# A change to a kernel

A Trainium2 kernel in raw Bass. Each change is traced through the code before it is run; then its result is given, and at the end why.

## The inputs

From the reference program:

~~~python
kernel_name = 'mk_sandwich_d1_jaxref_r4_0ae248'
_drawn_inputs = setup_inputs
def setup_inputs(seed: int=0):
    np.random.seed(seed)
    _w = jnp.asarray
    def _L0_attn_setup():
        import jax, jax.numpy as jnp
        import numpy as np
        B, S, D = (4, 512, 256)
        H, K = (16, 64)
        EPS = 0.001
        key = jax.random.key(seed)
        ks = jax.random.split(key, 11)
        s = 0.02
        return {'x': jax.random.normal(ks[0], (B, S, D), jnp.float32), 'Wq': jax.random.normal(ks[1], (D, H, K), jnp.float32) * s, 'bq': jnp.zeros((H, K), jnp.float32), 'Wk': jax.random.normal(ks[2], (D, H, K), jnp.float32) * s, 'bk': jnp.zeros((H, K), jnp.float32), 'Wv': jax.random.normal(ks[3], (D, H, K), jnp.float32) * s, 'bv': jnp.zeros((H, K), jnp.float32), 'Wo': jax.random.normal(ks[4], (H, K, D), jnp.float32) * s, 'bo': jnp.zeros((D,), jnp.float32), 'gamma': jnp.ones((D,), jnp.float32), 'beta': jnp.zeros((D,), jnp.float32)}
    _L0_attn_in = _L0_attn_setup()
    def _L0_ffn_setup():
        import jax, jax.numpy as jnp
        import numpy as np
        DIM = 256
        HIDDEN = 768
        SCALE = 1.0 / 127.0
        def _dequant(w_int, dtype):
            return w_int.astype(dtype) * jnp.asarray(SCALE, dtype)
        key = jax.random.key(seed)
        k_x, k_g, k_u, k_d = jax.random.split(key, 4)
        x = jax.random.normal(k_x, (4, 512, DIM), dtype=jnp.float32)
        w_gate = jax.random.randint(k_g, (HIDDEN, DIM), -127, 128, dtype=jnp.int32)
        w_up = jax.random.randint(k_u, (HIDDEN, DIM), -127, 128, dtype=jnp.int32)
        w_down = jax.random.randint(k_d, (DIM, HIDDEN), -127, 128, dtype=jnp.int32)
        return {'x': x, 'w_gate': w_gate, 'w_up': w_up, 'w_down': w_down}
    _L0_ffn_in = _L0_ffn_setup()
    _d = {'L0_attn_x': _L0_attn_in['x'], 'L0_attn_Wq': _L0_attn_in['Wq'], 'L0_attn_bq': _L0_attn_in['bq'], 'L0_attn_Wk': _L0_attn_in['Wk'], 'L0_attn_bk': _L0_attn_in['bk'], 'L0_attn_Wv': _L0_attn_in['Wv'], 'L0_attn_bv': _L0_attn_in['bv'], 'L0_attn_Wo': _L0_attn_in['Wo'], 'L0_attn_bo': _L0_attn_in['bo'], 'L0_attn_gamma': _L0_attn_in['gamma'], 'L0_attn_beta': _L0_attn_in['beta'], 'L0_ffn_w_gate': _L0_ffn_in['w_gate'], 'L0_ffn_w_up': _L0_ffn_in['w_up'], 'L0_ffn_w_down': _L0_ffn_in['w_down']}
    _x0 = _d['L0_attn_x']
    _d['L0_attn_x'] = jax.random.normal(jax.random.fold_in(jax.random.key(seed), 1), (2, 2048, 256), dtype=_x0.dtype)
    del _x0
    return _d
def setup_inputs(seed=0):
    import zlib
    import numpy as np
    out = dict(_drawn_inputs(seed))
    spreads = {'L0_attn_bq': (0.0, 0.8),
     'L0_attn_bk': (0.0, 2.0),
     'L0_attn_bv': (0.0, 0.349),
     'L0_attn_bo': (0.0, 0.1),
     'L0_attn_gamma': (1.0, 0.2),
     'L0_attn_beta': (0.0, 0.1)}
    factors = {'L0_attn_Wq': 8.0, 'L0_attn_Wk': 8.0, 'L0_attn_Wv': 8.0}
    for name, (base, spread) in spreads.items():
        noise = np.random.default_rng([zlib.crc32(name.encode()), seed]).standard_normal(out[name].shape)
        drawn = base * np.exp(spread * noise) if base else spread * noise
        out[name] = jnp.asarray(drawn.astype(out[name].dtype))
    for name, factor in factors.items():
        out[name] = (out[name] * factor).astype(out[name].dtype)
    return out
~~~

## The kernel

This version passes the check below. Parts that the changes do not touch are left out, as marked.

~~~python
from contextlib import ExitStack
import concourse.bass as bass
from concourse import mybir
P = 128
ALU = mybir.AluOpType
ACT = mybir.ActivationFunctionType
F32 = mybir.dt.float32
F32R = mybir.dt.float32r
F16 = mybir.dt.float16
I32 = mybir.dt.int32
AX_X = mybir.AxisListType.X
EPS_LN = 1e-5
EPS_ATTN = 1e-3
BLK = 512
RING = 4
PROBS = 8
AHEAD = 6
LO_AHEAD = 3
P_SHIFT = 5.545177444479562
LO_SCALE = 2048.0
CHUNKS_AT = (3, 11)
def lo_on_dve(t):
    return t % 8 in (0, 2, 5)
# ... lines 24 to 34 stand in the diff
        ins.then_inc(step, 1)
        dve.wait_ge(step, value + n[0])
    for t in range(tiles):
        ins = nc.vector.bn_stats(stats[:, t], src[:, t])
    then(ins)
    nc.vector.memset(v[:, :], 0.0)
    for t in range(tiles):
        ins = nc.vector.bn_aggr(mv[:, t], stats[:, t])
    then(ins)
    then(nc.vector.tensor_scalar(v[:, :], mv[:, :, 1], eps, None, ALU.add))
    then(nc.vector.tensor_scalar(w[:, :].bitcast(I32), v[:, :].bitcast(I32), 1, None, ALU.logical_shift_right))
    then(nc.vector.tensor_scalar(y[:, :].bitcast(I32), w[:, :].bitcast(I32), -1.0, RSQRT_SEED, ALU.mult, ALU.add))
    for _ in range(3):
        then(nc.vector.tensor_tensor(w[:, :], y[:, :], y[:, :], ALU.mult))
        then(nc.vector.scalar_tensor_tensor(out=w[:, :], in0=w[:, :], scalar=-0.5, in1=v[:, :],
# ... lines 50 to 60 stand in the diff
    DT = D // P
    KT = S // P
    NB = S // BLK
    TB = BLK // P
    STEPS = NB * KT
    AUX = NB + STEPS
    PRO_AUX = 2 * NB + 2 * KT
    PRO = NB * DT + KT * 2
    VW = 2 * K + 1
    DVE_LO, POOL_LO = lo_counts(STEPS - 1)
    HH = H // 2
    with ExitStack() as ctx:
        sb = lambda n, s, d: ctx.enter_context(nc.sbuf_tensor(n, s, d))
        sem = lambda n: ctx.enter_context(nc.semaphore(n))
        ps_score = ctx.enter_context(nc.psum_tensor("ps_score", [P, RING, BLK], F32))
        ps_aux = ctx.enter_context(nc.psum_tensor("ps_aux", [P, 2, BLK], F32))
        ps_ctx = ctx.enter_context(nc.psum_tensor("ps_ctx", [P, 2, BLK], F32))
        qA = [sb(f"q_hilo{u}", [P, S], F32R) for u in range(2)]
        kA = [sb(f"k_hihi{u}", [P, S], F32R) for u in range(2)]
        qB = [sb(f"q_hi_max{u}", [K + 1, S], F32R) for u in range(2)]
        kB = [sb(f"k_lo_one{u}", [K + 1, S], F32R) for u in range(2)]
# ... lines 82 to 95 left out
        ident = sb("ident", [P, P], F32)
# ... lines 97 to 104 left out
        mv = sb("mv", [P, TB, 2], F32)
        small = (stats, mv, *(sb(f"norm{k}", [P, TB], F32) for k in range(3)))
# ... lines 107 to 166 left out
        def walk(eng, prologue, head):
            with eng.Fori(0, B) as b:
                prologue(b)
                with eng.Fori(0, HH - 1) as i:
                    g = eng.snap(b * H + i * 2)
                    n = 0
                    for u in range(2):
                        n = head(b, i * 2, g, u, False, n)
                g = eng.snap(b * H + (H - 2))
                n = 0
                for u in range(2):
                    n = head(b, H - 2, g, u, True, n)
        block = ctx.enter_context(nc.Block())
        @block.sync
        def _(sp):
            sp.sem_inc(slot_full, 16)
            for u in range(2):
                sp.sem_inc(max_row[u], 16)
                sp.sem_inc(ctx_out[u], 16)
                sp.sem_inc(v_kept[u], 16)
            sp.dma_start(ident[:, :], ident_in).then_inc(const_in, 16)
            sp.dma_start(bias[:, :], bqk).then_inc(const_in, 16)
            def load_w(hd, g):
                sp.wait_ge(w_split, g + 1)
                sp.dma_start(w_raw[:, :, :], wqk_src[bass.ds(hd, 1)]).then_inc(w_in, 16)
            def fill(u, g):
                sp.wait_ge(staged, (g + 1) * NB + 1)
                for dst, src in ((qA[u][0:K], hi_st[0:K]), (qA[u][K:P], lo_st[0:K]),
                                 (kA[u][0:K], hi_st[K:P]), (kA[u][K:P], hi_st[K:P]),
                                 (qB[u][0:K], hi_st[0:K]), (kB[u][0:K], lo_st[K:P])):
                    sp.dma_start(dst.bitcast(F32), src).then_inc(slot_full, 16)
            def load_v(b, hd, u):
                sp.dma_start(V[u][:, :, :], v_scratch[bass.ds(b, 1), bass.ds(hd, 1)]).then_inc(v_full[u], 16)
            def max_row_in(u, blk, n):
                sp.wait_ge(negm_ready, n + 1)
                dst = qB[u][K:K + 1, blk * BLK:(blk + 1) * BLK].rearrange("o (p t) -> o p t", t=TB)
                sp.dma_start(dst.bitcast(F32), negm[:, blk % 2, :].bitcast(F32)).then_inc(max_row[blk % 2], 16)
            def prologue(b):
# ... lines 205 to 214 left out
                sp.dma_start(bv_all, bv.rearrange("(o n) -> o n", o=1).to_broadcast([P, H * K])).then_inc(bv_in, 16)
                for k in range(KT * 2):
                    sp.wait_ge(v_ready, b * KT * 2 + k + 1)
                    sp.dma_start(v_dst[bass.ds(b, 1), k % 2, k // 2], v_new[:, k % 2]).then_inc(v_kept[k % 2], 16)
# ... lines 219 to 239 left out
            for u in range(2):
                sp.wait_ge(ctx_out[u], (B * H * NB // 2 + 1) * 16)
        @block.gpsimd
        def _(pool):
# ... lines 244 to 246 left out
            def head(b, i, g, u, last, n):
                for t in range(STEPS):
# ... lines 249 to 252 left out
                    nc.gpsimd.tensor_tensor(p_l[:, r], p_f[:, r], p_h[:, r], ALU.subtract).then_inc(lo_pool, 1)
# ... lines 254 to 256 left out
        def _(act):
            act.sem_inc(exp_done, RING)
            def prologue(b):
# ... lines 260 to 265 left out
                nc.scalar.activation(wvh_v, wv_raw, ACT.Copy).then_inc(wvh_ready, 1)
                for k in range(KT * 2):
# ... lines 268 to 270 left out
                    nc.scalar.activation(v_new[:, k % 2, :, 0:K], vf, ACT.Copy).then_inc(vh_ready, 1)
                    act.wait_ge(vd_ready, b * KT * 2 + k + 1)
                    nc.scalar.activation(v_new[:, k % 2, :, K + 1:VW], vf, ACT.Copy, scale=LO_SCALE).then_inc(v_ready, 1)
            def head(b, i, g, u, last, n):
                for t in range(STEPS):
                    r, bank = t % PROBS, t % RING
# ... lines 277 to 279 left out
                    nc.scalar.activation(p_h[:, r], ps_score[:, bank], ACT.Exp, scale=K ** -0.5).then_inc(exp_done, 1)
# ... lines 281 to 283 left out
        def _(dve):
            dve.sem_inc(pro_free, RING)
            dve.sem_inc(max_read, 2)
            dve.sem_inc(ctx_free, 1)
            dve.sem_inc(w_split, 1)
            dve.sem_inc(staged, 1)
            nc.vector.memset(v_new[:, :, :, K:K + 1], 1.0)
            dve.wait_ge(const_in, 32)
            def split_w(hd, g):
# ... lines 293 to 297 left out
                nc.vector.tensor_tensor(w_l[:, :, :], w_raw[:, :, :], w_h[:, :, :].bitcast(F32),
                                        ALU.subtract).then_inc(w_split, 1)
            def stage(g, chunk, n, bank):
# ... lines 301 to 306 left out
                nc.vector.tensor_scalar(hi_w[:, cols], ps_aux[:, bank], b_col, None, ALU.add).then_inc(hi_ready, 1)
# ... lines 308 to 311 left out
            def maximum(hd, blk, kt, n, m, bank):
                tt, ch = divmod(kt, NB)
                dve.wait_ge(aux_full, n + 1)
                nc.vector.reduce_max(mx[:, blk % 2, tt, ch:ch + 1], ps_aux[:, bank], AX_X).then_inc(max_read, 1)
                if kt == KT - 1:
# ... lines 317 to 320 left out
                    nc.vector.tensor_scalar(negm[:, blk % 2], mrow[:, blk % 2], -1.0, P_SHIFT * K ** 0.5,
                                            ALU.mult, ALU.add).then_inc(negm_ready, 1)
            def low(hd, t):
                if lo_on_dve(t):
                    r = t % PROBS
                    dve.wait_ge(exp_done, hd * STEPS + t + 1 + RING)
                    nc.vector.tensor_tensor(p_l[:, r], p_f[:, r], p_h[:, r], ALU.subtract).then_inc(lo_dve, 1)
            def evacuate(j, hd):
# ... lines 329 to 332 left out
                nc.vector.tensor_scalar(four(b_sum[:, :, :]), acc[:, :, :, K + 1:VW], 1.0 / LO_SCALE, None,
                                        ALU.mult).then_inc(ev_step, 1)
# ... lines 335 to 337 left out
                nc.vector.tensor_tensor(four(ctx_u[:, :, :]), acc[:, :, :, 0:K], four(b_sum[:, :, :]),
                                        ALU.add).then_inc(ctx_free, 1)
                dve.wait_ge(ctx_free, nb + 2)
                dve.wait_ge(ctx_out[j % 2], (hd * (NB // 2) + j // 2) * 16 + 16)
                nc.vector.tensor_tensor(ctx_n[:, j % 2], ctx_u[:, :, :],
                                        rden[:, :].unsqueeze(2).to_broadcast([P, TB, K]), ALU.mult)\
                    .then_inc(ctx_ready, 1)
            def prologue(b):
                g0 = dve.snap(b * H)
                a0 = dve.snap(g0 * AUX)
                dve.wait_ge(x_in, b * 64 + 64)
# ... lines 349 to 354 stand in the diff
                    cols = slice(gr * BLK, (gr + 1) * BLK)
                    nc.vector.tensor_tensor(xTl[:, c, cols], ps_score[:, k % RING], xTh[:, c, cols].bitcast(F32),
                                            ALU.subtract).then_inc(pro_free, 1)
                split_w(0, g0)
                for c in range(NB):
                    stage(g0, c, a0 + c, c % 2)
                dve.wait_ge(wvh_ready, b + 1)
                nc.vector.tensor_tensor(wvl_v, wv_raw, wvh_v.bitcast(F32), ALU.subtract).then_inc(wv_ready, 1)
                split_w(1, g0 + 1)
                dve.wait_ge(bv_in, b * 16 + 16)
                for k in range(KT * 2):
                    half = k % 2
# ... lines 367 to 370 left out
                    nc.vector.tensor_tensor(vf, ps_score[:, k % RING], bv_all[:, half * BLK:(half + 1) * BLK],
                                            ALU.add).then_inc(pro_free, 1)
                    dve.wait_ge(vh_ready, b * KT * 2 + k + 1)
                    vf3 = vf.rearrange("p (h k) -> p h k", k=K)
                    nc.vector.tensor_tensor(vf3, vf3, v_new[:, k % 2, :, 0:K],
                                            ALU.subtract).then_inc(vd_ready, 1)
# ... lines 377 to 409 left out
        def _(pe):
            pe.sem_inc(pv_done, PROBS)
# ... lines 412 to 416 left out
            def project(g, chunk, bank):
# ... lines 418 to 422 left out
                parts = [(w, t, c) for c in range(DT) for w, t in ((w_h, xTh), (w_l, xTh), (w_h, xTl))]
                for m, (w, t, c) in enumerate(parts):
                    mm = nc.tensor.matmul(ps_aux[:, bank], w[:, c], t[:, c, cols],
                                          start=(m == 0), stop=(m == len(parts) - 1))
                mm.then_inc(aux_full, 1)
# ... lines 428 to 445 left out
            def weigh(u, g, t):
# ... lines 447 to 457 left out
                for q in range(TB):
# ... lines 459 to 462 left out
                    mm = nc.tensor.matmul(acc[:, 0:K + 1], p_l[:, r, q * P:(q + 1) * P], vt[:, 0:K + 1],
                                          start=False, stop=(kt == KT - 1 and q % 2 == 1),
                                          skip_group_check=True)
                mm.then_inc(pv_done, 1)
            def prologue(b):
# ... lines 468 to 470 left out
                for k in range(NB * DT):
                    gr, c = divmod(k, DT)
                    pe.wait_ge(ln_step, (b * NB + gr + 1) * NORM)
                    pe.wait_ge(pro_free, b * PRO + k + 1)
                    xg = x_half[gr // 2][:, gr % 2]
                    for t in range(TB):
                        mm = nc.tensor.transpose(ps_score[:, k % RING, t * P:(t + 1) * P],
                                                 xg[:, t, c * P:(c + 1) * P], ident[:, :])
                    mm.then_inc(pro_full, 1)
# ... lines 480 to 483 left out
                for k in range(KT * 2):
                    tt, half = divmod(k, 2)
                    pe.wait_ge(pro_free, b * PRO + NB * DT + k + 1)
                    toks, cols = slice(tt * P, (tt + 1) * P), slice(half * BLK, (half + 1) * BLK)
                    parts = [(t, w, c) for c in range(DT)
                             for t, w in ((xTh, wvh_v), (xTh, wvl_v), (xTl, wvh_v))]
                    for m, (t, w, c) in enumerate(parts):
                        mm = nc.tensor.matmul(ps_score[:, k % RING], t[:, c, toks], w[:, c, cols],
                                              start=(m == 0), stop=(m == len(parts) - 1))
                    mm.then_inc(pro_full, 1)
# ... lines 494 to 501 left out
            def head(b, i, g, u, last, n):
# ... lines 503 to 505 left out
                for t in range(STEPS):
# ... lines 507 to 510 left out
                        else:
                            project(g + u + 2, a, n % 2)
                        n += 1
                    if t + AHEAD < STEPS:
                        score(u, g + u, t + AHEAD)
                    elif not (last and u == 1):
                        score(1 - u, g + u + 1, t + AHEAD - STEPS)
                    for k in {0: (), 1: (t - 1, t)}.get(kt, (t,)):
# ... lines 519 to 585 stand in the diff
        u_full = sem("u_full")
        h_ready = sem("h_ready")
        h_hi = sem("h_hi")
        h_lo = sem("h_lo")
        o_full = sem("o_full")
        o_read = sem("o_read")
        end_step = sem("end_step")
        res_ready = sem("res_ready")
        stored = [sem(f"stored{u}") for u in range(2)]
# ... lines 595 to 816 stand in the diff
    import concourse.bacc as bacc
    from concourse.bass_utils import run_bass_kernel_spmd
    a = lambda v: np.ascontiguousarray(v)
    D, H, K = L0_attn_Wq.shape
    arrays = {
        "x": a(L0_attn_x),
        "wqk": a(np.concatenate([L0_attn_Wq, L0_attn_Wk], axis=2)),
        "bqk": a(np.concatenate([L0_attn_bq, L0_attn_bk], axis=1).T),
        "Wv": a(np.reshape(L0_attn_Wv, (D, H * K))),
        "bv": a(np.reshape(L0_attn_bv, (H * K,))),
        "Wo": a(np.reshape(L0_attn_Wo, (H * K, D))),
        "bo": a(np.reshape(L0_attn_bo, (D // P, P)).T),
        "gamma": a(L0_attn_gamma),
        "beta": a(L0_attn_beta),
        "wgT": a(np.transpose(L0_ffn_w_gate)),
        "wuT": a(np.transpose(L0_ffn_w_up)),
        "wdT": a(np.transpose(L0_ffn_w_down)),
        "ident": np.eye(P, dtype=np.float32),
    }
    nc = bacc.Bacc("TRN2", target_bir_lowering=False, num_devices=1)
    args = [nc.dram_tensor(f"in_{n}", v.shape, mybir.dt.from_np(v.dtype), kind="ExternalInput").ap()
# ... lines 838 to 842 left out
~~~

## The check

Each version is built for the chip and then run in the instruction-level simulator with its race detector on. The run must end, and the outputs must be finite and agree with the reference within bounds. A version can fail by a data race, a semaphore race, a deadlock, NaN or inf, wrong values, a read of memory that it has not written, or a refusal by the build. The simulator fills memory that was never written with NaN and refuses most reads of bytes that still belong to an earlier tile. The race detector takes semaphore waits and drains, with what follows from them, as order. Queue order serves between TensorE's matmuls and transposes, except in the row-tile case below; on another engine it does not order a compute instruction's write after an earlier compute instruction's read, whatever the distance. It also counts as data races, when nothing orders them, two engines on one PSUM bank and 32-partition quadrant, reads included; two matmuls from different row tiles of one tiling mode into one bank and quadrant; and two Pool instructions in which different Q7 cores both read or both write the same 16 partitions, the cores being counted from each operand's start partition. A wait on an engine's compute instruction covers its earlier compute instructions. Most reads of SBUF or PSUM bytes last written under another tensor's name are refused, padding included.

## Change 1, to the kernel above

~~~diff
--- before.py
+++ after.py
@@ -24,11 +24,12 @@
 def lo_counts(t):
     dve = sum(lo_on_dve(k) for k in range(t + 1))
     return dve, t + 1 - dve
-NORM = 15
+ROOT = 14
+NORM = ROOT + 1
 RSQRT_SEED = float(0x5F3759DF)
-def norm(nc, dve, dst, src, eps, small, step, value):
+def root(nc, dve, src, eps, small, step, value):
     stats, mv, v, y, w = small
-    tiles = dst.shape[1]
+    tiles = src.shape[1]
     n = [0]
     def then(ins):
         n[0] += 1
@@ -50,11 +51,15 @@
                                             op0=ALU.mult, op1=ALU.mult))
         then(nc.vector.scalar_tensor_tensor(out=y[:, :], in0=w[:, :], scalar=1.5, in1=y[:, :],
                                             op0=ALU.add, op1=ALU.mult))
-    for t in range(tiles):
+    assert n[0] == ROOT
+def norm(nc, dve, dst, src, eps, small, step, value):
+    root(nc, dve, src, eps, small, step, value)
+    _, mv, _, y, _ = small
+    for t in range(dst.shape[1]):
         ins = nc.vector.tensor_scalar(dst[:, t], src[:, t], mv[:, t, 0:1], y[:, t:t + 1], ALU.subtract, ALU.mult)
-    then(ins)
-    assert n[0] == NORM
-def attention(nc, x, wqk, bqk, Wv, bv, ident_in, v_scratch, scratch):
+    ins.then_inc(step, 1)
+    dve.wait_ge(step, value + NORM)
+def attention(nc, x, wqk, bqk, Wv, bv, ident_in, v_scratch, scratch, x_mean, x_root):
     B, S, D = x.shape
     H = wqk.shape[1]
     K = wqk.shape[2] // 2
@@ -349,6 +354,8 @@
                 for k in range(NB):
                     xg = x_half[k // 2][:, k % 2]
                     norm(nc, dve, xg, xg, EPS_LN, small, ln_step, (b * NB + k) * NORM)
+                    nc.vector.tensor_copy(x_mean[:, bass.ds(b * NB + k, 1)], mv[:, :, 0].unsqueeze(1))
+                    nc.vector.tensor_copy(x_root[:, bass.ds(b * NB + k, 1)], small[3][:, :].unsqueeze(1))
                 for k in range(NB * DT):
                     gr, c = divmod(k, DT)
                     dve.wait_ge(xh_ready, b * NB * DT + k + 1)
@@ -519,67 +526,74 @@
                         weigh(u, g, k)
                 return n
             walk(pe, prologue, head)
-def feed_forward(nc, x, scratch, Wo, bo, gamma, beta, wgT, wuT, wdT, ident_in, out):
+def feed_forward(nc, x, scratch, Wo, bo, gamma, beta, wgT, wuT, wdT, ident_in, out, x_mean, x_root):
     B, S, D = x.shape
     HK = Wo.shape[0]
     F = wgT.shape[1]
     DT, CT, FT = D // P, HK // P, F // P
     TB = BLK // P
     G = B * S // BLK
-    NA = CT + 2
-    ND = DT + 2
-    NS = 4 * NORM + 2
-    assert DT == 2 and G % 2 == 0
+    FEED = CT + DT
+    TURN = FEED + 2 * DT
+    CHAIN = 3 * ROOT + 4
+    assert DT == 2 and TB == 4 and CT % 2 == 0 and FT % 2 == 0 and G % 2 == 0 and G >= 4
+    def turn_base(g):
+        if isinstance(g, int) and g == G - 1:
+            return 2 * FEED + (G - 2) * TURN + 2 * DT
+        return g * TURN + 2 * FEED
+    def feed_at(f):
+        return range(f * CT // FT, (f + 1) * CT // FT)
     with ExitStack() as ctx:
         sb = lambda n, s, d: ctx.enter_context(nc.sbuf_tensor(n, s, d))
         sem = lambda n: ctx.enter_context(nc.semaphore(n))
         bank = lambda n, k: ctx.enter_context(nc.psum_tensor(n, [P, k, BLK], F32))
-        ps_a = bank("ps_a", 2)
+        ps_t = bank("ps_t", 2)
         ps_y = bank("ps_y", 2)
-        ps_d = bank("ps_d", 2)
-        ps_gu = bank("ps_gu", 2)
+        ps_g = bank("ps_g", 2)
+        ps_u = bank("ps_u", 2)
         id2 = sb("id2", [P, P], F32)
         bo_c = sb("bo_c", [P, DT], F32)
         gam = sb("gam", [P, D], F32)
         bet = sb("bet", [P, D], F32)
-        raw = sb("raw", [P, DT * F], F32)
-        raw_i = sb("raw_i", [P, DT * F], I32)
+        raw = sb("raw", [P, DT * F], I32)
         wo = [sb(f"wo{m}", [P, CT, D], F32R) for m in "hl"]
         wg = [sb(f"wg{m}", [P, DT, F], F32R) for m in "hl"]
         wu = [sb(f"wu{m}", [P, DT, F], F32R) for m in "hl"]
         wd = [sb(f"wd{m}", [P, FT, D], F32R) for m in "hl"]
         c_in = sb("c_in", [P, TB, HK], F32)
-        x_t = sb("x_t", [P, TB, D], F32)
+        x_t = [sb(f"x_t{u}", [P, TB, D], F32) for u in range(2)]
         cT = [sb(f"cT{m}", [P, CT, BLK], F32R) for m in "hl"]
         yT = sb("yT", [P, DT, BLK], F32)
         xn = sb("xn", [P, TB, D], F32)
         z = sb("z", [P, TB, D], F32)
-        x1 = [sb(f"x1_{u}", [P, TB, D], F32) for u in range(2)]
+        late = sb("late", [P, 5, TB * D], F32)
+        tokens = lambda n: late[:, n].rearrange("p (t d) -> p t d", t=TB)
+        halves = lambda n: late[:, n].rearrange("p (c n) -> p c n", c=DT)
+        sg, hf, oT = halves(0), halves(1), halves(2)
+        o_tok = tokens(3)
+        x1 = [sb("x1_0", [P, TB, D], F32), tokens(4)]
         xn2 = sb("xn2", [P, TB, D], F32)
-        oT = sb("oT", [P, DT, BLK], F32)
         nT = [sb(f"nT{m}", [P, DT, BLK], F32R) for m in "hl"]
-        sg = sb("sg", [P, BLK], F32)
-        hf = sb("hf", [P, 2, BLK], F32)
         hT = [sb(f"hT{m}", [P, FT, BLK], F32R) for m in "hl"]
         st2 = sb("st2", [P, TB, 6], F32)
         mv2 = sb("mv2", [P, TB, 2], F32)
         small = (st2, mv2, *(sb(f"norm2_{k}", [P, TB], F32) for k in range(3)))
-        s_const = sem("s_const")
-        raw_in = sem("raw_in")
-        raw_f = sem("raw_f")
-        raw_hi = sem("raw_hi")
-        raw_done = sem("raw_done")
+        const_loaded = sem("const_loaded")
+        w_loaded = [sem(f"w_loaded{k}") for k in range(4)]
+        w_float = sem("w_float")
+        w_hi = sem("w_hi")
+        w_parts = sem("w_parts")
         c_loaded = sem("c_loaded")
-        x_loaded = sem("x_loaded")
-        a_full = sem("a_full")
-        a_free = sem("a_free")
+        x_loaded = [sem(f"x_loaded{u}") for u in range(2)]
+        x_used = sem("x_used")
+        centred = sem("centred")
+        xn_ready = sem("xn_ready")
+        t_full = sem("t_full")
+        t_free = sem("t_free")
         c_hi = sem("c_hi")
         y_full = sem("y_full")
         y_read = sem("y_read")
-        norm_step = sem("norm_step")
-        x_used = sem("x_used")
-        d_full = sem("d_full")
-        d_free = sem("d_free")
+        chain_step = sem("chain_step")
         n_hi = sem("n_hi")
         g_full = sem("g_full")
         silu_done = sem("silu_done")
@@ -595,222 +609,337 @@
         xv = x.rearrange("b (g t p) d -> (b g) p t d", p=P, t=TB)
         ov = out.rearrange("b (g t p) d -> (b g) p t d", p=P, t=TB)
         cv = scratch.rearrange("b (g t p) n -> (b g) p t n", p=P, t=TB)
-        weights = [(Wo.rearrange("(c p) n -> p c n", p=P), wo, False),
-                   (wgT.rearrange("(c p) n -> p c n", p=P), wg, True),
-                   (wuT.rearrange("(c p) n -> p c n", p=P), wu, True),
-                   (wdT.rearrange("(c p) n -> p c n", p=P), wd, True)]
-        def pieces():
-            for src, dst, ints in weights:
-                c, n = src.shape[1], src.shape[2]
-                k = max(1, DT * F // n)
-                for a in range(0, c, k):
-                    e = min(c, a + k)
-                    yield src[:, a:e], [d[:, a:e] for d in dst], ints, (e - a, n)
-        def walk(eng, before, after):
-            before(0, 0)
-            with eng.Fori(0, G // 2 - 1) as i:
-                g = eng.snap(i * 2)
-                before(g + 1, 1)
-                after(g, 0)
-                before(g + 2, 0)
-                after(g + 1, 1)
-            before(G - 1, 1)
-            after(G - 2, 0)
-            after(G - 1, 1)
+        flat = late[:, :, :].rearrange("p a n -> p (a n)")
+        cut = lambda a, c, n: flat[:, a:a + c * n].rearrange("p (c n) -> p c n", c=c)
+        stage_o = cut(0, CT, D)
+        stage_g = cut(CT * D, DT, F).bitcast(I32)
+        stage_d = cut(CT * D + DT * F, FT, D).bitcast(I32)
+        stage_u = raw[:, :].rearrange("p (c n) -> p c n", c=DT)
+        assert CT * D + 2 * DT * F <= 5 * TB * D
+        weights = [(Wo.rearrange("(c p) n -> p c n", p=P), stage_o, wo),
+                   (wgT.rearrange("(c p) n -> p c n", p=P), stage_g, wg),
+                   (wuT.rearrange("(c p) n -> p c n", p=P), stage_u, wu),
+                   (wdT.rearrange("(c p) n -> p c n", p=P), stage_d, wd)]
+        def walk(eng, feed, chain, turn, end):
+            feed(0, 0)
+            feed(1, 1)
+            chain(0, 0)
+            turn(0, 0, True, True, True)
+            with eng.Fori(0, (G - 4) // 2) as i:
+                g = eng.snap(i * 2 + 1)
+                turn(g, 1, False, True, True)
+                turn(g + 1, 0, False, True, True)
+            turn(G - 3, 1, False, True, True)
+            turn(G - 2, 0, False, False, True)
+            turn(G - 1, 1, False, False, False)
+            end(G - 1, 1)
+        nothing = lambda g, u: None
         block = ctx.enter_context(nc.Block())
         @block.sync
         def _(sp):
             row = lambda v: v.rearrange("(o n) -> o n", o=1).to_broadcast([P, D])
+            def load_c(g, transposed):
+                if transposed is not None:
+                    sp.wait_ge(t_full, transposed)
+                sp.dma_start(c_in[:, :, :], cv[bass.ds(g, 1)]).then_inc(c_loaded, 16)
+            def load_x(g, u):
+                sp.wait_ge(x_used, g + 1)
+                sp.dma_start(x_t[u][:, :, :], xv[bass.ds(g, 1)]).then_inc(x_loaded[u], 16)
+            def load_w(k):
+                src, stage, _ = weights[k]
+                sp.dma_start(stage, src).then_inc(w_loaded[k], 16)
+            def store(g, u):
+                sp.wait_ge(res_ready, g + 2)
+                sp.dma_start(ov[bass.ds(g, 1)], x1[u][:, :, :]).then_inc(stored[u], 16)
             for u in range(2):
                 sp.sem_inc(stored[u], 16)
-            sp.dma_start(id2[:, :], ident_in).then_inc(s_const, 16)
-            sp.dma_start(bo_c[:, :], bo).then_inc(s_const, 16)
-            sp.dma_start(gam[:, :], row(gamma)).then_inc(s_const, 16)
-            sp.dma_start(bet[:, :], row(beta)).then_inc(s_const, 16)
-            for n, (src, dst, ints, (c, w)) in enumerate(pieces()):
-                if n:
-                    sp.wait_ge(raw_done, n)
-                to = raw_i if ints else raw
-                sp.dma_start(to[:, 0:c * w].rearrange("p (c n) -> p c n", c=c), src).then_inc(raw_in, 16)
-            def before(g, u):
-                sp.wait_ge(a_free, g * NA + 2)
-                sp.dma_start(c_in[:, :, :], cv[bass.ds(g, 1)]).then_inc(c_loaded, 16)
-                sp.wait_ge(x_used, g + 1)
-                sp.dma_start(x_t[:, :, :], xv[bass.ds(g, 1)]).then_inc(x_loaded, 16)
-            def after(g, u):
-                sp.wait_ge(res_ready, g + 1)
-                sp.dma_start(ov[bass.ds(g, 1)], x1[u][:, :, :]).then_inc(stored[u], 16)
-            walk(sp, before, after)
+            sp.dma_start(id2[:, :], ident_in).then_inc(const_loaded, 16)
+            load_c(0, None)
+            load_w(0)
+            sp.dma_start(bo_c[:, :], bo).then_inc(const_loaded, 16)
+            load_x(0, 0)
+            load_x(1, 1)
+            sp.dma_start(gam[:, :], row(gamma)).then_inc(const_loaded, 16)
+            sp.dma_start(bet[:, :], row(beta)).then_inc(const_loaded, 16)
+            load_c(1, CT)
+            for k in range(1, 4):
+                load_w(k)
+            load_c(2, FEED + CT)
+            load_x(2, 0)
+            def turn(g, u, first, feeds, chains):
+                if not first:
+                    store(g - 1, 1 - u)
+                if feeds and not (isinstance(g, int) and g == G - 3):
+                    load_c(g + 3, turn_base(g) + DT + CT)
+                    load_x(g + 3, 1 - u)
+            walk(sp, nothing, nothing, turn, store)
             for u in range(2):
                 sp.wait_ge(stored[u], 16 * (G // 2 + 1))
         @block.scalar
         def _(act):
             act.sem_inc(o_read, 2 * DT)
-            act.sem_inc(silu_done, 1)
-            act.wait_ge(s_const, 64)
-            def before(g, u):
-                for k in range(CT):
-                    act.wait_ge(a_full, g * NA + k + 1)
-                    nc.scalar.activation(cT[0][:, k], ps_a[:, k % 2], ACT.Copy).then_inc(c_hi, 1)
+            act.sem_inc(silu_done, 2)
+            def hi_c(g, k, item):
+                act.wait_ge(t_full, item + 1)
+                nc.scalar.activation(cT[0][:, k], ps_t[:, k % 2], ACT.Copy).then_inc(c_hi, 1)
+            def copy_y(g):
                 for c in range(DT):
                     act.wait_ge(y_full, g * DT + c + 1)
                     nc.scalar.activation(yT[:, c], ps_y[:, c], ACT.Identity, bias=bo_c[:, c:c + 1])\
                         .then_inc(y_read, 1)
-            def after(g, u):
+            def prepare(k):
+                _, stage, parts = weights[k]
+                act.wait_ge(w_loaded[k], 16)
+                if k:
+                    nc.scalar.activation(stage.bitcast(F32), stage, ACT.Copy, scale=1.0 / 127.0).then_inc(w_float, 1)
+                    act.wait_ge(w_float, k)
+                nc.scalar.activation(parts[0][:, :, :], stage.bitcast(F32) if k else stage, ACT.Copy).then_inc(w_hi, 1)
+            def feed(g, u):
+                if g == 0:
+                    act.wait_ge(const_loaded, 64)
+                    prepare(0)
+                for k in range(CT):
+                    hi_c(g, k, g * FEED + k)
+                copy_y(g)
+                if g == 0:
+                    for k in range(1, 4):
+                        prepare(k)
+            def turn(g, u, first, feeds, chains):
+                base = turn_base(g)
                 for c in range(DT):
-                    act.wait_ge(d_full, g * ND + c + 1 + ND)
-                    nc.scalar.activation(nT[0][:, c], ps_d[:, c], ACT.Copy).then_inc(n_hi, 1)
+                    act.wait_ge(t_full, base + c + 1)
+                    nc.scalar.activation(nT[0][:, c], ps_t[:, c], ACT.Copy).then_inc(n_hi, 1)
+                def hi_h(f):
+                    act.wait_ge(h_ready, g * FT + f + 3)
+                    nc.scalar.activation(hT[0][:, f], hf[:, f % 2], ACT.Copy).then_inc(h_hi, 1)
                 act.wait_ge(o_full, g * DT + DT)
                 for f in range(FT):
                     act.wait_ge(g_full, g * FT + f + 1)
                     act.wait_ge(h_ready, g * FT + f + 1)
-                    nc.scalar.activation(sg[:, :], ps_gu[:, 0], ACT.Silu).then_inc(silu_done, 1)
-                    act.wait_ge(h_ready, g * FT + f + 2)
-                    nc.scalar.activation(hT[0][:, f], hf[:, f % 2], ACT.Copy).then_inc(h_hi, 1)
+                    nc.scalar.activation(sg[:, f % 2], ps_g[:, f % 2], ACT.Silu).then_inc(silu_done, 1)
+                    if feeds:
+                        for k in feed_at(f):
+                            hi_c(g + 2, k, base + DT + k)
+                    if f:
+                        hi_h(f - 1)
+                hi_h(FT - 1)
+                if feeds:
+                    copy_y(g + 2)
                 for c in range(DT):
                     act.wait_ge(o_full, g * DT + c + 1 + DT)
                     nc.scalar.activation(oT[:, c], ps_y[:, c], ACT.Copy).then_inc(o_read, 1)
-            walk(act, before, after)
+            walk(act, feed, nothing, turn, nothing)
         @block.gpsimd
         def _(pool):
             pool.sem_inc(h_lo, 2)
-            def after(g, u):
+            pool.sem_inc(res_ready, 1)
+            def norm_x(g, u):
+                if not (isinstance(g, int) and g == 0):
+                    pool.wait_ge(chain_step, (g - 1) * CHAIN + 1)
+                pool.wait_ge(x_loaded[u], (g - u) * 8 + 16)
+                stat = lambda v: v[:, bass.ds(g, 1)].rearrange("p o t -> p (o t)").unsqueeze(2)\
+                    .to_broadcast([P, TB, D])
+                nc.gpsimd.tensor_tensor(xn[:, :, :], x_t[u][:, :, :], stat(x_mean), ALU.subtract)\
+                    .then_inc(centred, 1)
+                pool.wait_ge(centred, g + 1)
+                nc.gpsimd.tensor_tensor(xn[:, :, :], xn[:, :, :], stat(x_root), ALU.mult).then_inc(xn_ready, 1)
+            def residual(g, u):
+                pool.wait_ge(end_step, (g + 1) * NORM)
+                nc.gpsimd.tensor_tensor(x1[u][:, :, :], x1[u][:, :, :], o_tok[:, :, :], ALU.add)\
+                    .then_inc(res_ready, 1)
+            def turn(g, u, first, feeds, chains):
                 for f in range(FT):
                     pool.wait_ge(h_hi, g * FT + f + 1)
                     nc.gpsimd.tensor_tensor(hT[1][:, f], hf[:, f % 2], hT[0][:, f].bitcast(F32),
                                             ALU.subtract).then_inc(h_lo, 1)
-            walk(pool, lambda g, u: None, after)
+                    if f == 1 and not first:
+                        residual(g - 1, 1 - u)
+                if feeds:
+                    norm_x(g + 2, u)
+            walk(pool, norm_x, nothing, turn, residual)
         @block.vector
         def _(dve):
-            dve.sem_inc(a_free, 2)
-            dve.sem_inc(d_free, 2)
-            dve.sem_inc(h_ready, 1)
-            dve.sem_inc(x_used, 1)
-            dve.wait_ge(s_const, 64)
-            quantised = 0
-            for n, (src, dst, ints, (c, w)) in enumerate(pieces()):
-                dve.wait_ge(raw_in, 16 * (n + 1))
-                flat = raw[:, 0:c * w].rearrange("p (c n) -> p c n", c=c)
-                if ints:
-                    if n:
-                        dve.wait_ge(raw_done, n)
-                    ri = raw_i[:, 0:c * w].rearrange("p (c n) -> p c n", c=c)
-                    nc.vector.tensor_scalar(flat, ri, 1.0 / 127.0, None, ALU.mult).then_inc(raw_f, 1)
-                    quantised += 1
-                    dve.wait_ge(raw_f, quantised)
-                nc.vector.tensor_copy(dst[0], flat).then_inc(raw_hi, 1)
-                dve.wait_ge(raw_hi, n + 1)
-                nc.vector.tensor_tensor(dst[1], flat, dst[0].bitcast(F32), ALU.subtract).then_inc(raw_done, 1)
-            def before(g, u):
-                s0 = g * NS
+            dve.sem_inc(t_free, 2)
+            dve.sem_inc(h_ready, 2)
+            dve.sem_inc(x_used, 2)
+            dve.wait_ge(const_loaded, 64)
+            def prepare(k):
+                _, stage, parts = weights[k]
+                dve.wait_ge(w_hi, k + 1)
+                nc.vector.tensor_tensor(parts[1][:, :, :], stage.bitcast(F32) if k else stage, parts[0][:, :, :].bitcast(F32),
+                                        ALU.subtract).then_inc(w_parts, 1)
+            def lo_c(g, k):
+                dve.wait_ge(c_hi, g * CT + k + 1)
+                nc.vector.tensor_tensor(cT[1][:, k], ps_t[:, k % 2], cT[0][:, k].bitcast(F32),
+                                        ALU.subtract).then_inc(t_free, 1)
+            def add_x(g, item):
+                dve.wait_ge(xn_ready, g + 1)
+                for c in range(2):
+                    dve.wait_ge(t_full, item + c + 1)
+                    half = slice(2 * c, 2 * c + 2)
+                    nc.vector.tensor_tensor(z[:, half], ps_t[:, c].rearrange("p (t d) -> p t d", d=D), xn[:, half],
+                                            ALU.add).then_inc(t_free, 1)
+                dve.wait_ge(t_free, item + 2 + 2)
+            _, mv, _, y, _ = small
+            col = lambda t: (mv[:, t, 0:1], y[:, t:t + 1])
+            def root_z(g, u):
+                root(nc, dve, z, EPS_ATTN, small, chain_step, g * CHAIN)
+            def gamma_beta(g, u):
+                for t in range(TB):
+                    ins = nc.vector.scalar_tensor_tensor(out=z[:, t], in0=z[:, t], scalar=col(t)[0], in1=gam[:, :],
+                                                         op0=ALU.subtract, op1=ALU.mult)
+                ins.then_inc(chain_step, 1)
+                dve.wait_ge(chain_step, g * CHAIN + ROOT + 1)
+                for t in range(TB):
+                    ins = nc.vector.scalar_tensor_tensor(out=z[:, t], in0=z[:, t], scalar=col(t)[1], in1=bet[:, :],
+                                                         op0=ALU.mult, op1=ALU.add)
+                ins.then_inc(chain_step, 1)
+                dve.wait_ge(chain_step, g * CHAIN + ROOT + 2)
+            def root_again(g, u):
+                root(nc, dve, z, EPS_LN, small, chain_step, g * CHAIN + ROOT + 2)
+            def first_residual(g, u):
+                for t in range(TB):
+                    ins = nc.vector.tensor_scalar(z[:, t], z[:, t], *col(t), ALU.subtract, ALU.mult)
+                ins.then_inc(chain_step, 1)
+                dve.wait_ge(chain_step, g * CHAIN + 2 * ROOT + 3)
+                dve.wait_ge(stored[u], (g - u) * 8 + 16)
+                nc.vector.tensor_tensor(x1[u][:, :, :], x_t[u][:, :, :], z[:, :, :], ALU.add).then_inc(x_used, 1)
+                dve.wait_ge(x_used, g + 3)
+            def norm_x1(g, u):
+                norm(nc, dve, xn2, x1[u], EPS_LN, small, chain_step, g * CHAIN + 2 * ROOT + 3)
+            def last_norm(g, u):
+                norm(nc, dve, o_tok, o_tok, EPS_LN, small, end_step, g * NORM)
+            def feed(g, u):
+                if g == 0:
+                    prepare(0)
                 for k in range(CT):
-                    dve.wait_ge(c_hi, g * CT + k + 1)
-                    nc.vector.tensor_tensor(cT[1][:, k], ps_a[:, k % 2], cT[0][:, k].bitcast(F32),
-                                            ALU.subtract).then_inc(a_free, 1)
-                dve.wait_ge(x_loaded, g * 16 + 16)
-                norm(nc, dve, xn, x_t, EPS_LN, small, norm_step, s0)
-                for c in range(2):
-                    dve.wait_ge(a_full, g * NA + CT + c + 1)
-                    half = slice(2 * c, 2 * c + 2)
-                    nc.vector.tensor_tensor(z[:, half], ps_a[:, c].rearrange("p (t d) -> p t d", d=D), xn[:, half],
-                                            ALU.add).then_inc(a_free, 1)
-                dve.wait_ge(a_free, g * NA + NA + 2)
-                norm(nc, dve, xn, z, EPS_ATTN, small, norm_step, s0 + NORM)
-                wide = lambda v: v[:, :].unsqueeze(1).to_broadcast([P, TB, D])
-                nc.vector.tensor_tensor(xn[:, :, :], xn[:, :, :], wide(gam), ALU.mult).then_inc(norm_step, 1)
-                dve.wait_ge(norm_step, s0 + 2 * NORM + 1)
-                nc.vector.tensor_tensor(xn[:, :, :], xn[:, :, :], wide(bet), ALU.add).then_inc(norm_step, 1)
-                dve.wait_ge(norm_step, s0 + 2 * NORM + 2)
-                norm(nc, dve, z, xn, EPS_LN, small, norm_step, s0 + 2 * NORM + 2)
-                dve.wait_ge(stored[u], (g - u) * 8 + 16)
-                nc.vector.tensor_tensor(x1[u][:, :, :], x_t[:, :, :], z[:, :, :], ALU.add).then_inc(x_used, 1)
-                dve.wait_ge(x_used, g + 2)
-                dve.wait_ge(d_full, g * ND + DT)
-                norm(nc, dve, xn2, x1[u], EPS_LN, small, norm_step, s0 + 3 * NORM + 2)
-            def after(g, u):
+                    lo_c(g, k)
+                if g == 0:
+                    add_x(0, CT)
+                    for k in range(1, 4):
+                        prepare(k)
+            def chain(g, u):
+                for piece in (root_z, gamma_beta, root_again, first_residual, norm_x1):
+                    piece(g, u)
+                add_x(1, FEED + CT)
+            def turn(g, u, first, feeds, chains):
+                base = turn_base(g)
                 for c in range(DT):
                     dve.wait_ge(n_hi, g * DT + c + 1)
-                    nc.vector.tensor_tensor(nT[1][:, c], ps_d[:, c], nT[0][:, c].bitcast(F32),
-                                            ALU.subtract).then_inc(d_free, 1)
+                    nc.vector.tensor_tensor(nT[1][:, c], ps_t[:, c], nT[0][:, c].bitcast(F32),
+                                            ALU.subtract).then_inc(t_free, 1)
                 for f in range(FT):
                     dve.wait_ge(u_full, g * FT + f + 1)
-                    dve.wait_ge(silu_done, g * FT + f + 2)
+                    dve.wait_ge(silu_done, g * FT + f + 3)
                     dve.wait_ge(h_lo, g * FT + f + 1)
-                    nc.vector.tensor_tensor(hf[:, f % 2], ps_gu[:, 1], sg[:, :], ALU.mult).then_inc(h_ready, 1)
+                    nc.vector.tensor_tensor(hf[:, f % 2], ps_u[:, f % 2], sg[:, f % 2], ALU.mult)\
+                        .then_inc(h_ready, 1)
+                    if feeds:
+                        for k in feed_at(f):
+                            lo_c(g + 2, k)
+                    if f == 0 and not first:
+                        last_norm(g - 1, 1 - u)
+                    if f == 1 and chains:
+                        root_z(g + 1, 1 - u)
+                    if f == 2 and chains:
+                        gamma_beta(g + 1, 1 - u)
+                    if f == 3 and chains:
+                        root_again(g + 1, 1 - u)
+                if chains:
+                    first_residual(g + 1, 1 - u)
+                    norm_x1(g + 1, 1 - u)
+                if feeds:
+                    add_x(g + 2, base + DT + CT)
+                item = base + DT + (FEED if feeds else 0)
+                dve.wait_ge(res_ready, g + 1)
                 for c in range(2):
-                    dve.wait_ge(d_full, g * ND + DT + c + 1 + ND)
-                    nc.vector.tensor_copy(z[:, 2 * c:2 * c + 2], ps_d[:, c].rearrange("p (t d) -> p t d", d=D))\
-                        .then_inc(d_free, 1)
-                dve.wait_ge(d_free, g * ND + ND + 2)
-                norm(nc, dve, z, z, EPS_LN, small, end_step, g * NORM)
-                nc.vector.tensor_tensor(x1[u][:, :, :], x1[u][:, :, :], z[:, :, :], ALU.add).then_inc(res_ready, 1)
-            walk(dve, before, after)
+                    dve.wait_ge(t_full, item + c + 1)
+                    nc.vector.tensor_copy(o_tok[:, 2 * c:2 * c + 2],
+                                          ps_t[:, c].rearrange("p (t d) -> p t d", d=D)).then_inc(t_free, 1)
+                dve.wait_ge(t_free, item + DT + 2)
+            walk(dve, feed, chain, turn, last_norm)
         @block.tensor
         def _(pe):
-            pe.sem_inc(d_full, ND)
             pe.sem_inc(o_full, DT)
-            pe.wait_ge(s_const, 64)
-            pe.wait_ge(raw_done, len(list(pieces())))
+            pe.wait_ge(const_loaded, 64)
             def product(dst, terms):
                 passes = [(w[m], t[k]) for w, t in terms for m, k in ((0, 0), (1, 0), (0, 1))]
                 for n, (w, t) in enumerate(passes):
                     mm = nc.tensor.matmul(dst, w, t, start=(n == 0), stop=(n == len(passes) - 1))
                 return mm
-            def turn_back(dst, src, c):
-                for t in range(2):
-                    for w in range(DT):
-                        mm = nc.tensor.transpose(dst[:, (t * DT + w) * P:(t * DT + w + 1) * P],
-                                                 src[:, w, (2 * c + t) * P:(2 * c + t + 1) * P], id2[:, :])
-                return mm
-            def before(g, u):
+            def turn_back(src, item):
+                for c in range(2):
+                    pe.wait_ge(t_free, item + c + 1)
+                    for t in range(2):
+                        for w in range(DT):
+                            mm = nc.tensor.transpose(ps_t[:, c, (t * DT + w) * P:(t * DT + w + 1) * P],
+                                                     src[:, w, (2 * c + t) * P:(2 * c + t + 1) * P], id2[:, :])
+                    mm.then_inc(t_full, 1)
+            def turn_tile(bank_of, src, item):
+                pe.wait_ge(t_free, item + 1)
+                for t in range(TB):
+                    mm = nc.tensor.transpose(ps_t[:, bank_of, t * P:(t + 1) * P], src(t), id2[:, :])
+                mm.then_inc(t_full, 1)
+            def turn_c(k, item):
+                turn_tile(k % 2, lambda t: c_in[:, t, k * P:(k + 1) * P], item)
+            def project_out(g, item):
+                pe.wait_ge(t_free, item + 1 + 2)
+                for c in range(DT):
+                    pe.wait_ge(o_read, g * DT + c + 1)
+                    product(ps_y[:, c], [([w[:, k, c * P:(c + 1) * P] for w in wo], [t[:, k] for t in cT])
+                                         for k in range(CT)]).then_inc(y_full, 1)
+            def feed(g, u):
                 pe.wait_ge(c_loaded, g * 16 + 16)
                 for k in range(CT):
-                    pe.wait_ge(a_free, g * NA + k + 1)
-                    for t in range(TB):
-                        mm = nc.tensor.transpose(ps_a[:, k % 2, t * P:(t + 1) * P],
-                                                 c_in[:, t, k * P:(k + 1) * P], id2[:, :])
-                    mm.then_inc(a_full, 1)
-                pe.wait_ge(a_free, g * NA + CT + 2)
-                pe.wait_ge(o_read, (g + 1) * DT)
+                    turn_c(k, g * FEED + k)
+                if g == 0:
+                    pe.wait_ge(w_parts, 1)
+                project_out(g, g * FEED + CT - 1)
+                pe.wait_ge(y_read, g * DT + DT)
+                turn_back(yT, g * FEED + CT)
+            def turn(g, u, first, feeds, chains):
+                base = turn_base(g)
+                pe.wait_ge(chain_step, (g + 1) * CHAIN)
                 for c in range(DT):
-                    product(ps_y[:, c], [([w[:, k, c * P:(c + 1) * P] for w in wo], [t[:, k] for t in cT])
-                                         for k in range(CT)]).then_inc(y_full, 1)
-                pe.wait_ge(y_read, g * DT + DT)
-                for c in range(2):
-                    pe.wait_ge(a_free, g * NA + CT + c + 1)
-                    turn_back(ps_a[:, c], yT, c).then_inc(a_full, 1)
-            def after(g, u):
-                pe.wait_ge(norm_step, g * NS + NS)
-                for c in range(DT):
-                    pe.wait_ge(d_free, g * ND + c + 1)
-                    for t in range(TB):
-                        mm = nc.tensor.transpose(ps_d[:, c, t * P:(t + 1) * P], xn2[:, t, c * P:(c + 1) * P],
-                                                 id2[:, :])
-                    mm.then_inc(d_full, 1)
-                pe.wait_ge(d_free, g * ND + DT + 2)
+                    turn_tile(c, lambda t: xn2[:, t, c * P:(c + 1) * P], base + c)
+                if first:
+                    pe.wait_ge(w_parts, 4)
+                pe.wait_ge(t_free, base + DT + 2)
+                if feeds:
+                    pe.wait_ge(c_loaded, (g + 2) * 16 + 16)
                 for f in range(FT):
                     fs = slice(f * P, (f + 1) * P)
-                    for m, (w, full, free) in enumerate(((wg, g_full, silu_done), (wu, u_full, h_ready))):
+                    for ps, w, full, free in ((ps_g, wg, g_full, silu_done), (ps_u, wu, u_full, h_ready)):
                         pe.wait_ge(free, g * FT + f + 1)
-                        product(ps_gu[:, m], [([v[:, c, fs] for v in w], [t[:, c] for t in nT])
-                                              for c in range(DT)]).then_inc(full, 1)
+                        product(ps[:, f % 2], [([v[:, c, fs] for v in w], [t[:, c] for t in nT])
+                                               for c in range(DT)]).then_inc(full, 1)
+                    if feeds:
+                        for k in feed_at(f):
+                            turn_c(k, base + DT + k)
+                if feeds:
+                    project_out(g + 2, base + DT + CT - 1)
                 pe.wait_ge(h_lo, g * FT + FT + 2)
-                pe.wait_ge(y_read, G * DT if isinstance(g, int) else (g + 2) * DT)
                 for c in range(DT):
+                    pe.wait_ge(y_read, (g + 2) * DT + c + 1 if feeds else G * DT)
+                    if feeds and c == 1:
+                        turn_back(yT, base + DT + CT)
+                    if not feeds and not chains:
+                        pe.wait_ge(o_read, g * DT + c + 1 + DT)
                     product(ps_y[:, c], [([w[:, f, c * P:(c + 1) * P] for w in wd], [t[:, f] for t in hT])
                                          for f in range(FT)]).then_inc(o_full, 1)
                 pe.wait_ge(o_read, (g + 3) * DT)
-                for c in range(2):
-                    pe.wait_ge(d_free, g * ND + DT + c + 1)
-                    turn_back(ps_d[:, c], oT, c).then_inc(d_full, 1)
-            walk(pe, before, after)
+                turn_back(oT, base + DT + (FEED if feeds else 0))
+            walk(pe, feed, nothing, turn, nothing)
 def program(nc, x, wqk, bqk, Wv, bv, Wo, bo, gamma, beta, wgT, wuT, wdT, ident, out):
     B, S, _ = x.shape
     scratch = nc.dram_tensor("heads", (B, S, Wo.shape[0]), F32, kind="Internal").ap()
     v_scratch = nc.dram_tensor("v_heads", (B, wqk.shape[1], P, S // P, wqk.shape[2] + 1), F16, kind="Internal").ap()
     nc.disable_value_cache = True
-    attention(nc, x, wqk, bqk, Wv, bv, ident, v_scratch, scratch)
-    feed_forward(nc, x, scratch, Wo, bo, gamma, beta, wgT, wuT, wdT, ident, out)
+    groups, tiles = B * S // BLK, BLK // P
+    with nc.sbuf_tensor("x_mean", [P, groups, tiles], F32) as x_mean, \
+            nc.sbuf_tensor("x_root", [P, groups, tiles], F32) as x_root:
+        attention(nc, x, wqk, bqk, Wv, bv, ident, v_scratch, scratch, x_mean, x_root)
+        feed_forward(nc, x, scratch, Wo, bo, gamma, beta, wgT, wuT, wdT, ident, out, x_mean, x_root)
 def kernel(L0_attn_x, L0_attn_Wq, L0_attn_bq, L0_attn_Wk, L0_attn_bk, L0_attn_Wv, L0_attn_bv, L0_attn_Wo,
            L0_attn_bo, L0_attn_gamma, L0_attn_beta, L0_ffn_w_gate, L0_ffn_w_up, L0_ffn_w_down):
     import numpy as np
~~~

### Trace

1. Hunks in order.
 - `norm` is split into `root` (ROOT = 14 steps) plus a final scaling step. NORM stays 15.
 - `attention` takes `x_mean` and `x_root`, and after each layer norm copies `mv[:, :, 0]` and `small[3]` into them.
 - `feed_forward` gets new constants and new PSUM tensors ps_t, ps_g, ps_u beside ps_y (2 banks each, 8 in all). `late` holds sg, hf, oT, o_tok, x1[1] and, before them, three weight stages. There are two x_t buffers and many renamed semaphores.
 - The new `walk` has feed, chain, turn and end. All five engine programs are rewritten, and Pool now does x's normalisation and the last residual.
 - `program` allocates x_mean and x_root around both phases.

2. Constants: CT=8, DT=2, FT=6, TB=4, G=8, FEED=10, TURN=14, CHAIN=46. In `root`, stats, aggr, eps, shift and seed give 5, and three rounds of 3 give 9, total 14, so the assert holds. A chain counts 14, 16, 30, 31, then 31+15=46, matching the bases `ROOT + 2` and `2 * ROOT + 3`.

3. Attention copies. Are mv and y overwritten by the next norm while the copies read them? The next `root` waits on its bn_stats increment before bn_aggr writes mv, and that wait covers the earlier DVE copies. `small[3]` is y in `(stats, mv, v, y, w)`. Both tensors are 8*4*4 = 128 bytes per partition and outlive the attention scope. Whether x_half's token layout equals `(g t p)` is decided in omitted lines.

4. SBUF in feed_forward: about 193.5 thousand bytes of about 208 KiB, so there is room. `late` is 5*1024 = 5120 floats; the stages take 2048 + 1536 + 1536 = 5120, exactly full, under one tensor name. ACT's first sg write follows g_full 1, which PE produces after `pe.wait_ge(w_parts, 4)`. Every stage read is over by then. x1[1] is written by DVE after several self-waits that come after prepare(3), which closes that reuse as well.

5. Weight preparation. ACT converts I32 to F32 in place, element for element, then waits `w_float` k, copies the high part and raises w_hi. DVE waits w_hi k+1 before subtracting. Each load has its own semaphore.

6. ps_t items. Feed 0 uses 0..9, feed 1 uses 10..19, and turn 0 has base 20: 20,21 for nT, 22..31 for the feed of group 2, 32,33 for o. Turn 6 has base 104 and four items; turn 7 has base 2*10+6*14+4 = 108. t_free starts at 2 and item n waits for n+1, meaning item n-2 has been freed. All bases are even, so the bank parity agrees.

7. Loads. load_c(1) waits t_full 8 and load_c(2) waits 18, each after the c_in reads. load_x(2) waits x_used 3, raised by first_residual(0). In turn g, load_c(g+3) waits base+10 and load_x(g+3) waits x_used g+4, raised by first_residual(g+1). The last load is for group 7, issued at g=4. The final stored value is 16+4*16 = 80, as waited.

8. Pool. norm_x(1) waits chain_step 1, the first step of root_z(0), which follows add_x(0); xn is therefore free. DVE at f=2 and f=3 needs only Pool's f=0 and f=1, so no cycle arises there.

9. The inner f loop. silu_done, h_ready and h_lo start at 2. PE at f=2 waits silu_done 3, meaning silu(0) is done; sg, hf, ps_g and ps_u each alternate in two places. ACT rewrites sg[0] at f=2 after h_ready 3, which is after DVE's read. This holds.

10. ps_y and o_read. Is the free count right now that group g+2 is projected inside turn g? The lines are:
 - ACT start: `act.sem_inc(o_read, 2 * DT)`, value 4.
 - ACT increments only in `nc.scalar.activation(oT[:, c], ps_y[:, c], ACT.Copy).then_inc(o_read, 1)`, at the end of a turn.
 - PE in project_out: `pe.wait_ge(o_read, g * DT + c + 1)`.

 feed(0) waits 1 and 2; feed(1) waits 3 and 4. All pass at value 4.

11. Turn 0: PE calls `project_out(g + 2, base + DT + CT - 1)`, so inside it g is 2 and c=0 waits o_read >= 2*2+0+1 = 5. The value is 4. The fifth increment needs ACT to finish oT[:, 0] of turn 0, which waits `o_full, g * DT + c + 1 + DT` = 3. o_full starts at 2, and its next increment is PE's down product, which stands after project_out in the same PE stream. PE therefore waits for ACT, which waits for PE.

12. Could ACT reach o_read 5 another way? Before the oT copies ACT runs `copy_y(g + 2)`, which waits y_full 2*2+0+1 = 5. y_full is 4 after the two feeds, and its fifth increment is the very product that PE has not issued. ACT is blocked there too. No other line increments o_read: the semaphore is used only by this block's ACT and PE programs, all printed.

13. Is the number itself off, or has an initial credit been misread? After turn g-1, o_read is 4+2g. The final branch waits `g * DT + c + 1 + DT`, that is 2g+c+3, which is o(g-1, c) read; at g=7 it is 17 and 18, and 18 is reached after turn 6. The end-of-turn wait `(g + 3) * DT` is 6 at g=0, again 4+2. Both fit a start of 4. The wait in project_out within turn g is 2(g+2)+c+1 = 2g+c+5, two above what turn g-1 can deliver. The old code had the same rate, `(g + 1) * DT`, but `before(2)` ran after `after(0)`, so 6 was reachable. The moved call is what breaks it.

14. Does PE reach this point? It needs chain_step 46 (DVE chain(0)), w_parts 4, t_free 24 (20 items plus two nT frees plus 2) and c_loaded 48. The f loop's waits are met as in step 9. lo_c for group 2 goes on in parallel, so `pe.wait_ge(t_free, item + 1 + 2)` with item 29 (32) is met: 2 initial plus 30 freed. Everything up to the o_read wait goes through.

15. Are there races before the stall? yT is rewritten by copy_y(1) after y_full 3, a PE product later than turn_back(0). cT is rewritten in feed(1) after t_full 11, later than project_out(0). c_in and xn are covered in steps 7 and 8. None is seen.

16. Weighing: the circular wait in turn 0 happens on every schedule. PE is held at o_read 5, ACT at y_full 5, and then DVE in add_x(2) and SP follow. The residual doubts (the x_half layout, attention's SBUF total) are only possible. The forecast is that the run stalls in the first turn of feed_forward.

Verdict before the run: it deadlocks (chance of passing: 3 in 100).

### Result

The version deadlocked.

~~~text
DeadlockException: Deadlock detected!
simulate(): machine quiescent with 47 timeline(s) still parked — deadlock:
  core 0 I-29512: parked on SemWait { wait: SyncWait { sync_type: semaphore, id: 157, ant_name: Some("y_full"), wait_mode: sem_ge_imm, wait_value: Some(5), wait_reg: None }, receive_overhead_ns: 8 }
  core 0 I-30353: parked on SemWait { wait: SyncWait { sync_type: semaphore, id: 165, ant_name: Some("h_hi"), wait_mode: sem_ge_reg, wait_value: None, wait_reg: Some("Pool_tmp_30350") }, receive_overhead_ns: 35 }
  core 0 I-30981: parked on SemWait { wait: SyncWait { sync_type: semaphore, id: 154, ant_name: Some("t_full"), wait_mode: sem_ge_imm, wait_value: Some(31), wait_reg: None }, receive_overhead_ns: 7 }
  core 0 I-33867: parked on SemWait { wait: SyncWait { sync_type: semaphore, id: 168, ant_name: Some("o_read"), wait_mode: sem_ge_imm, wait_value: Some(5), wait_reg: None }, receive_overhead_ns: 29 }
[cut]
~~~

## Trying a fix

Steps 11 to 13 found it: PE's parked `o_read` 5 is `project_out(2)` in turn 0 against a credit of 4, and ACT's `y_full` 5 is that product. Moving the call two groups ahead needs credit `3 * DT`, with the other two waits raised by `DT`.

~~~diff
--- before.py
+++ after.py
@@ -678,5 +678,5 @@
         @block.scalar
         def _(act):
-            act.sem_inc(o_read, 2 * DT)
+            act.sem_inc(o_read, 3 * DT)
             act.sem_inc(silu_done, 2)
             def hi_c(g, k, item):
@@ -925,8 +925,8 @@
                         turn_back(yT, base + DT + CT)
                     if not feeds and not chains:
-                        pe.wait_ge(o_read, g * DT + c + 1 + DT)
+                        pe.wait_ge(o_read, g * DT + c + 1 + 2 * DT)
                     product(ps_y[:, c], [([w[:, f, c * P:(c + 1) * P] for w in wd], [t[:, f] for t in hT])
                                          for f in range(FT)]).then_inc(o_full, 1)
-                pe.wait_ge(o_read, (g + 3) * DT)
+                pe.wait_ge(o_read, (g + 4) * DT)
                 turn_back(oT, base + DT + (FEED if feeds else 0))
             walk(pe, feed, nothing, turn, nothing)
~~~

With credit 6, turn 0's projection waits 5 and 6 and passes. In turn g it waits 2g+5 and 2g+6, exactly the two `oT` copies of turn g-1. The end wait 2g+8 still means this turn's copies; the last turn's 19 and 20 are met after turn 6. `y_read` still guards `ps_y` within a turn. The recounted later turns close, but none has run yet, so a hidden race remains the main risk. Chance of passing: 87 in 100.

The patched version passed the check.

The pass confirms that the run ends and agrees with the reference in the simulator; the patched version was not run on a chip. The patch cures the fault and gives up no overlap. No run tested the two raised waits alone. One phrase is loose enough to mislead: "Moving the call two groups ahead". The projection now runs two groups ahead of the down product, but moved by one turn, hence one `DT` more.

## Why change 1 failed

A wait may ask only for increments that do not depend on the waiting engine's own later instructions. That follows from each engine's in-order stream.

In the passing kernel `before(2)` came after `after(0)`, so its wait for 6 = 4 + 2 could be met.

By the code, the wait can never be met. The Trainium skill's page on debugging hangs names unsatisfiable semaphore waits as a cause, so a chip would hang too (not run).

The trace in hindsight. The forecast was right, by the true cause, and steps 10 to 12 decided it. One slip is in step 13: "two above what turn g-1 can deliver". Turn g-1 leaves 2g + 4, so the waits 2g + 5 and 2g + 6 are one above for c = 0 and two above for c = 1. Step 14's count is borne out, since a wait is parked at `t_full` 31 after 30 items. Step 3 rested partly on left-out lines for x_half's layout. The patched version leaves those lines alone and passes, so the doubt is closed for the simulator. Step 16 also left attention's SBUF total open; the build went through.

To carry over. When a software pipeline issues a producer one stage earlier, recompute each semaphore's initial credit and every wait on it. Then check that no increment a moved wait needs depends, directly or through another engine, on an instruction behind that wait in its own engine's stream.
